# A change to a kernel

A Trainium2 kernel in raw Bass. Each change is traced through the code before it is run; then its result is given, and at the end why.

## The inputs

From the reference program:

~~~python
kernel_name = 'mk_gnn_ffn_d1_gnn_r8_e6b54f'
_drawn_inputs = setup_inputs
def setup_inputs(seed: int=0):
    np.random.seed(seed)
    _w = jnp.asarray
    def _rec_inputs():
        import jax
        import jax.numpy as jnp
        _gk = jax.random.key(seed)
        x = -0.0006008 + 1.001 * jax.random.normal(jax.random.fold_in(_gk, 1), (6250, 256), jnp.float32)
        src = jax.random.randint(jax.random.fold_in(_gk, 2), (100000,), 0, 6250, jnp.int32)
        dst = jax.random.randint(jax.random.fold_in(_gk, 3), (100000,), 0, 6250, jnp.int32)
        _o = jnp.argsort(dst, stable=True)
        src = src[_o]
        dst = dst[_o]
        return (x, src, dst)
    x, src, dst = _rec_inputs()
    def _L0_gnn_setup():
        import jax, jax.numpy as jnp
        import numpy as np
        N_NODES = 1250
        N_EDGES = 40000
        D_IN = 256
        D_OUT = 256
        key = jax.random.key(seed)
        k1, k2, k3, k4 = jax.random.split(key, 4)
        x = jax.random.normal(k1, (N_NODES, D_IN), dtype=jnp.float32)
        edge_index = jax.random.randint(k2, (2, N_EDGES), 0, N_NODES, dtype=jnp.int64)
        weight = jax.random.normal(k3, (2 * D_IN, D_OUT), dtype=jnp.float32) / np.sqrt(2 * D_IN)
        bias = jax.random.normal(k4, (D_OUT,), dtype=jnp.float32)
        return {'x': x, 'edge_index': edge_index, 'weight': weight, 'bias': bias}
    _L0_gnn_all = _L0_gnn_setup()
    _L0_gnn_in = {k: v for k, v in _L0_gnn_all.items() if k in ('weight', 'bias')}
    del _L0_gnn_all
    def _L0_ffn_setup():
        import math
        import jax, jax.numpy as jnp
        import numpy as np
        CAPACITY_FACTOR = 1.25
        key = jax.random.key(seed)
        ks = jax.random.split(key, 5)
        B, L, D, F, E = (8, 1024, 256, 1024, 8)
        h = jax.random.normal(ks[0], (B, L, D), dtype=jnp.float32)
        gate_w = jax.random.normal(ks[1], (D, E), dtype=jnp.float32) * 0.02
        gate_b = jnp.zeros((E,), dtype=jnp.float32)
        w1 = jax.random.normal(ks[2], (E, D, F), dtype=jnp.float32) * (1.0 / math.sqrt(D))
        b1 = jnp.zeros((E, F), dtype=jnp.float32)
        w2 = jax.random.normal(ks[3], (E, F, D), dtype=jnp.float32) * (1.0 / math.sqrt(F))
        b2 = jnp.zeros((E, D), dtype=jnp.float32)
        return {'h': h, 'gate_w': gate_w, 'gate_b': gate_b, 'w1': w1, 'b1': b1, 'w2': w2, 'b2': b2}
    _L0_ffn_all = _L0_ffn_setup()
    _L0_ffn_in = {k: v for k, v in _L0_ffn_all.items() if k in ('gate_w', 'gate_b', 'w1', 'b1', 'w2', 'b2')}
    del _L0_ffn_all
    return {'x': x, 'src': src, 'dst': dst, 'L0_gnn_weight': _L0_gnn_in['weight'], 'L0_gnn_bias': _L0_gnn_in['bias'], 'L0_ffn_gate_w': _L0_ffn_in['gate_w'], 'L0_ffn_gate_b': _L0_ffn_in['gate_b'], 'L0_ffn_w1': _L0_ffn_in['w1'], 'L0_ffn_b1': _L0_ffn_in['b1'], 'L0_ffn_w2': _L0_ffn_in['w2'], 'L0_ffn_b2': _L0_ffn_in['b2']}
def setup_inputs(seed=0):
    import zlib
    import numpy as np
    out = dict(_drawn_inputs(seed))
    spreads = {'L0_ffn_gate_b': (0.0, 0.1), 'L0_ffn_b1': (0.0, 0.8), 'L0_ffn_b2': (0.0, 0.8)}
    factors = {}
    for name, (base, spread) in spreads.items():
        noise = np.random.default_rng([zlib.crc32(name.encode()), seed]).standard_normal(out[name].shape)
        drawn = base * np.exp(spread * noise) if base else spread * noise
        out[name] = jnp.asarray(drawn.astype(out[name].dtype))
    for name, factor in factors.items():
        out[name] = (out[name] * factor).astype(out[name].dtype)
    return out
~~~

## The kernel

This version passes the check below. Parts that the changes do not touch are left out, as marked.

~~~python
import numpy as np
import concourse.bass as bass
from concourse import mybir
from contextlib import ExitStack
FP32 = mybir.dt.float32
BF16 = mybir.dt.bfloat16
I32 = mybir.dt.int32
I16 = mybir.dt.int16
ALU = mybir.AluOpType
ACT = mybir.ActivationFunctionType
AX = mybir.AxisListType.X
P = 128
N = 6250
D = 256
E_EDGES = 100000
NB = -(-N // P)
LAST = N - (NB - 1) * P
TQ = 4
QE = TQ * P
QH = 98
NQ = 2 * QH
QS = 4
FULLQ = E_EDGES // QE
TAIL = E_EDGES - FULLQ * QE
PAD_DST = 16383
XG = 7
XA = 6
LASTA = LAST // 16 * 16
ROWSA = (FULLQ - QH) // 16 * 16
NG = NB // XG
EX = 8
F = 1024
JF = F // P
KD = D // P
CAP = -(-5 * N // (4 * EX))
CH = -(-CAP // P)
SLOTS = CH * P
ROW = 260
C_OFF, C_RSTD, C_GATE, C_NODE = D, D + 1, D + 2, D + 3
EPS = 1e-5
AW = D + 1
TRIPS = NQ // QS
C0 = EX
TABW = 2 * TRIPS + 6
NSLOTS = 2 * TRIPS + EX * CH + 6
RV = EX + 1
DISP_ROWS = EX * SLOTS + P
FAR = 1 << 20
def gnn_moe_layer(nc, x, src, dst, gnn_w, gnn_b, gate_w, gate_b, w1, b1, w2, b2, out):
    ds = bass.ds
    xn_d = nc.dram_tensor("xn_d", (N, D), FP32, kind="Internal").ap()
    disp_d = nc.dram_tensor("disp_d", (DISP_ROWS, ROW), FP32, kind="Internal").ap()
    ctx = ExitStack()
    with ctx:
        def sb(name, shape, dt):
            return ctx.enter_context(nc.sbuf_tensor(name, shape, dt))
        def pb(name, shape):
            return ctx.enter_context(nc.psum_tensor(name, shape, FP32))
        def sem(name):
            return ctx.enter_context(nc.semaphore(name))
        w1_sb = sb("w1_sb", [P, KD, EX * F], FP32)
        w2_sb = sb("w2_sb", [P, JF, EX * D], FP32)
        acc = sb("acc", [P, NB * AW], FP32)
# ... lines 64 to 85 left out
        qtab = sb("qtab", [1, NQ + QS, 2], I16)
# ... lines 87 to 96 left out
        row = sb("row", [P, ROW], FP32)
        slot = sb("slot", [P, 1], I32)
        sm = sb("sm", [P, 32], FP32)
# ... lines 100 to 114 left out
        def carve(flat, at, n):
            return flat[:, at:at + n]
        XW = XG * D
# ... lines 118 to 170 left out
        sel_ready = sem("sel_ready")
        visit_done = sem("visit_done")
        acc_done = sem("acc_done")
# ... lines 174 to 178 left out
        cat_ready = sem("cat_ready")
# ... lines 180 to 185 left out
        stat2_ready = sem("stat2_ready")
        deg_ready = sem("deg_ready")
        ln2_ready = sem("ln2_ready")
# ... lines 189 to 217 left out
        def chunks(t):
            return t - (C0 - 1)
        @block.sync
        def _(sp):
            def load_x(g):
                blocks = XG if g < NG - 1 else XG - 1
                pieces = ((0, 4), (4, XG)) if g == 0 else ((0, blocks),)
                for lo, hi in pieces:
                    sp.dma_start(xin[g][:, lo * D:hi * D].rearrange("p (b d) -> p b d", d=D),
                                 x[ds((g * XG + lo) * P, (hi - lo) * P), :].rearrange("(b p) d -> p b d", p=P)
                                 ).then_inc(xin_rest if lo else xin_in[g], 16)
                if g == NG - 1:
                    for lo, hi in ((0, LASTA), (LASTA, LAST)):
                        sp.dma_start(xin[g][lo:hi, (XG - 1) * D:XG * D], x[(NB - 1) * P + lo:(NB - 1) * P + hi, :]
                                     ).then_inc(xin_in[g], 16)
            def store_xn(g):
                blocks = XG if g < NG - 1 else XG - 1
                sp.dma_start(xn_d[ds(g * (XG * P), blocks * P), :].rearrange("(b p) d -> p b d", p=P),
                             xin[g][:, 0:blocks * D].rearrange("p (b d) -> p b d", d=D)).then_inc(xn_out, 16)
                if g == NG - 1:
                    for lo, hi in ((0, LASTA), (LASTA, LAST)):
                        sp.dma_start(xn_d[(NB - 1) * P + lo:(NB - 1) * P + hi, :],
                                     xin[g][lo:hi, (XG - 1) * D:XG * D]).then_inc(xn_out, 16)
            load_x(0)
            sp.wait_ge(stage_clear, 2)
# ... lines 243 to 249 left out
            def fill_block(i):
                sp.dma_start(disp_d[0:EX * SLOTS, :].rearrange("(e i p) c -> i p e c", p=P, i=CH)[ds(i, 1), :, :, :]
                             .rearrange("i p e c -> p (i e) c"),
                             hid[:, 0:ROW].rearrange("p (a c) -> p a c", a=1).to_broadcast((P, EX, ROW))
                             ).then_inc(fill_out, 16)
# ... lines 255 to 264 left out
            def load_weights(e, half):
                if half == 0:
                    for k in range(KD):
                        sp.dma_start(w1_sb[:, k, ds(e * F, F)],
                                     w1[ds(e, 1), k * P:(k + 1) * P, :].rearrange("e p f -> p (e f)")
                                     ).then_inc(weights_in, 16)
                else:
                    for j in range(0, JF, 4):
                        sp.dma_start(w2_sb[:, j:j + 4, ds(e * D, D)],
                                     w2[ds(e, 1), j * P:(j + 4) * P, :].rearrange("e (j p) f -> p (e j) f", p=P)
                                     ).then_inc(weights_in, 16)
# ... lines 276 to 278 left out
            def next_block(t, known):
                if known is None:
                    sp.load([blk2], ntab[0:1, ds(t, 1)])
                    return sp.snap(sp.snap(blk2, min_val=0, max_val=NB - 2) * P)
                return known * P
            def load_node(t, known=None, rows=P):
                b = next_block(t, known)
                if not (isinstance(t, int) and t == 0):
                    sp.wait_ge(xb_free, t)
                sp.dma_start(xb[0:rows, :], x[ds(b, rows), :]).then_inc(xb_in, 16)
            def load_xs(t):
                sp.sem_inc(sp_turn, 1)
                sp.load(code, ctab[0:1, ds(t, 1), :])
                sp.dma_start(xs[:, :], disp_d[ds(sp.snap(code[0], min_val=0, max_val=EX * SLOTS), P), :]
                             ).then_inc(xs_in, 16)
            def load_ys(t):
                sp.load(code, ctab[0:1, ds(t, 1), :])
                first = sp.snap(code[0], min_val=0, max_val=EX * SLOTS)
                e = sp.snap(code[1], min_val=0, max_val=EX - 1)
                if not isinstance(t, int):
                    sp.wait_ge(res_out, 16 * chunks(t))
                sp.dma_start(ys[:, :], disp_d[ds(first, P), :]).then_inc(ys_in, 16)
                sp.dma_start(b2_b[:, :], b2[ds(e, 1), :].to_broadcast((P, D))).then_inc(ys_in, 16)
            def trip(t, node=True, chunk=True, known=None, rows=P, next_known=None, next_rows=P, next_node=True,
                     weights=False, prev=True):
                if weights:
                    load_weights(t, 0)
                    load_weights(t, 1)
                if node:
                    if known is None:
                        sp.load([blk], ntab[0:1, ds(t, 1)])
                    b = sp.snap(sp.snap(blk, min_val=0, max_val=NB - 2) * P) if known is None else known * P
                    sp.wait_ge(x1_ready, t + 1)
                    sp.dma_start(out[ds(b, rows), :], row[0:rows, 0:D]).then_inc(x1_out, 16)
                    if next_node:
                        load_node(t + 1, next_known, next_rows)
                if chunk:
                    sp.wait_ge(code_ready, chunks(t))
                    sp.wait_ge(xc_ready, chunks(t))
                    if prev:
                        sp.sem_inc(sp_turn, 1)
                        sp.wait_ge(disp_out, 16 * t)
                        sp.wait_ge(x1_out, 16 * t)
                    load_xs(t + 1)
                    load_ys(t)
# ... lines 324 to 361 left out
        def _(pool):
# ... lines 363 to 374 left out
            pool.memset(half3[:, :], 1.5)
            pool.memset(ring[:, :, D:AW], 1.0).then_inc(pool_step, 1)
            pool.wait_ge(pool_step, 1)
            pool.affine_select(out=ident[:, :], in_=ident[:, :], compare_op=ALU.not_equal, fill=1.0,
# ... lines 379 to 412 left out
            def gather(t, k, j):
                if j == 0 and k % 2 == 0:
                    pool.wait_ge(idx_ready, t * 2 + (k // 2 + 1))
                pool.wait_ge(ring_free, (t * QS + k) * TQ + j + 1)
                pool.sem_inc(pool_turn, 1)
                pool.indirect_dma_start(
                    ring[:, (k % 2) * TQ + j, 0:D], None, xn_d[:, :],
                    bass.IndirectOffsetOnAxis(ap=idx[:, k * TQ + j:k * TQ + j + 1], axis=0)
                ).then_inc(gathered[(k % 2) * TQ + j], 16)
            def dispatch(t, rows=P, fill=False):
                pool.wait_ge(x1_out, 16)
                if fill:
                    pool.sem_inc(pool_turn, 1)
                    pool.wait_ge(fill_out, 16 * (t + 1))
                    pool.sem_inc(pool_turn, 1)
                pool.wait_ge(row_ready, t + 1)
                pool.sem_inc(pool_turn, 1)
                pool.indirect_dma_start(
                    disp_d[:, :], bass.IndirectOffsetOnAxis(ap=slot[0:rows, 0:1], axis=0), sent[0:rows, :], None,
                    bounds_check=EX * SLOTS - 1, oob_is_err=False).then_inc(disp_out, 16)
            def results(t):
                pool.wait_ge(res_ready, chunks(t))
                pool.sem_inc(pool_turn, 1)
                pool.indirect_dma_start(
                    out[:, :], bass.IndirectOffsetOnAxis(ap=node_i[:, 0:1], axis=0), ys[:, 0:D], None,
                    bounds_check=N - 1, oob_is_err=False).then_inc(res_out, 16)
            def quad(t, k):
                for j in range(TQ):
                    gather(t, k, j)
            def scatters(t, prev=True, chunk=True, rows=P, fill=False):
                if prev:
                    dispatch(t, rows, fill)
                if chunk:
                    results(t)
# ... lines 447 to 476 left out
        def _(act):
            def rsqrt_start(to, of, tmp, plus=0.0):
                act.activation(tmp, of, ACT.Ln, bias=plus)
                act.drain()
                return act.activation(to, tmp, ACT.Exp, scale=-0.5)
            act.preload_act_table_set("natural_log_exp_and_others")
            act.wait_ge(consts, 1)
            def rstd_start(first, groups):
                lo, hi = first * XG, (first + groups) * XG
                act.wait_ge(var1_ready, first + groups)
                rsqrt_start(nt1[:, lo:hi], mv1[:, 2 * lo + 1:2 * hi:2], ln1[:, lo:hi], eps_t[:, :]
                            ).then_inc(ln1_ready, 1)
# ... lines 489 to 505 left out
            def gather_rows(t, half):
                act.activation(idx[:, half * 2 * TQ:(half + 1) * 2 * TQ].rearrange("p (q j) -> p q j", j=TQ),
                               src_t[:, ds(t * QS + half * 2, 2), :], ACT.Copy).then_inc(idx_ready, 1)
            gather_rows(0, 0)
            act.wait_ge(valid_ready, 1)
            blk = act.alloc_register("node_block")
            code = [act.alloc_register(n) for n in ("chunk_row", "chunk_expert")]
            last, end, t_reg = (act.alloc_register(n) for n in ("last_node_slot", "chunk_end", "slot"))
            def prepare_node(t, known=None):
                if known is None:
                    act.load([blk], ntab[0:1, ds(t, 1)])
                    known = act.snap(blk, min_val=0, max_val=NB - 2)
                act.wait_ge(xb_in, 16 * (t + 1))
                act.wait_ge(deg_ready, t + 1)
                act.activation(cat[:, 0:D], xb[:, :], ACT.Identity, scale=rstd1[:, ds(known, 1)],
                               bias=off1[:, ds(known, 1)])
                act.activation(cat[:, D:2 * D], acc[:, ds(known * AW, D)], ACT.Identity, scale=sm[:, 21:22]
                               ).then_inc(cat_ready, 1)
            def late_trip(t, node=True, prev=True, next_node=True, next_known=None):
                c = chunks(t)
                if prev:
# ... lines 527 to 549 left out
            def chunk_rows(c):
                act.wait_ge(xs_in, 16 * c)
                act.activation(hid[:, 0:D], xs[:, 0:D], ACT.Identity, scale=xs[:, C_RSTD:C_RSTD + 1],
                               bias=xs[:, C_OFF:C_OFF + 1]).then_inc(xc_ready, 1)
            def out_bias(c):
                act.wait_ge(ys_in, 32 * c)
                act.activation(b2_b[:, :], b2_b[:, :], ACT.Identity, scale=ys[:, C_GATE:C_GATE + 1]
                               ).then_inc(bias_ready, 1)
            def exponent(t):
                act.wait_ge(logit_ready, t + 1)
                act.activation(g8[:, 1, :], g8[:, 0, :], ACT.Exp, scale=-1.0, bias=sm[:, 16:17],
                               accum_out=sm[:, 17:18])
                if not isinstance(t, int):
                    act.wait_ge(disp_out, 16 * t)
                act.activation(sent[:, :], row[:, :], ACT.Copy).then_inc(exp_ready, 1)
            def row_norm(t):
                act.wait_ge(z_ready, t + 1)
# ... lines 567 to 578 left out
            def hidden(c, h):
                act.wait_ge(hid_ps, 2 * c - 1 + h)
                act.activation(hid[:, h * 512:(h + 1) * 512], ps_h[:, h * 512:(h + 1) * 512],
                               ACT.Copy).then_inc(hid_ready, 1)
            def relus(c, e):
                for h in range(2):
                    act.wait_ge(hidt_ps, 2 * c - 1 + h)
                    for j in range(h * 4, h * 4 + 4):
                        done = act.activation(hid_t[:, j, :], ps_t[:, j, :], ACT.Relu,
                                              bias=b1_t[:, ds(e * JF + j, 1)])
                    done.then_inc(hidt_ready, 1)
            def next_row(t):
                act.wait_ge(var2_ready, t + 1)
                rsqrt_start(sm[:, 12:13], sm[:, 9:10], sm[:, 11:12], eps_t[:, :]).then_inc(ln2_ready, 1)
                act.wait_ge(stat2_ready, t + 1)
                act.activation(xl[:, :], row[:, 0:D], ACT.Identity, scale=row[:, C_RSTD:C_RSTD + 1],
                               bias=row[:, C_OFF:C_OFF + 1]).then_inc(xl_ready, 1)
            def trip(t, chunk=True, next_known=None):
                c = chunks(t)
                act.wait_ge(xl_ps, t + 1)
                act.activation(cat_t[:, 0:KD, :], ps_a[:, 0:KD, :], ACT.Copy).then_inc(xlt_ready, 1)
                gather_rows(t, 1)
                if chunk:
                    chunk_rows(c)
                    act.load(code, ctab[0:1, ds(t, 1), :])
                    e = act.snap(code[1], min_val=0, max_val=EX - 1)
                act.wait_ge(cat_ps, t + 1)
                act.activation(cat_t[:, :, :], ps_a[:, :, :], ACT.Copy).then_inc(catt_ready, 1)
                if chunk:
                    act.wait_ge(xc_ps, c)
                    act.activation(xc_t, ps_t[:, 0:KD, :], ACT.Copy).then_inc(xct_ready, 1)
                    out_bias(c)
                exponent(t)
                row_norm(t)
                if chunk:
                    hidden(c, 0)
                act.wait_ge(count_ps, t + 1)
                gather_rows(t + 1, 0)
                if chunk:
                    hidden(c, 1)
                    relus(c, e)
                next_row(t)
                prepare_node(t + 1, next_known)
# ... lines 622 to 646 left out
        def _(pe):
# ... lines 648 to 679 left out
            def visit(t, k, s, final, between=()):
                ps = ps_q[s]
                for j in range(TQ):
                    pe.wait_ge(gathered[(k % 2) * TQ + j], 16 * (2 * t + k // 2 + 1))
                    mm = pe.matmul(ps[:, 0:AW], sel[:, s, j, :], ring[:, (k % 2) * TQ + j, 0:AW],
                                   start=(j == 0), stop=(j == TQ - 1), skip_group_check=True)
                    if final:
                        mm.then_inc(ring_free, 1)
                    if j == TQ - 1:
                        if final:
                            mm = pe.matmul(ps[:, AW + 1:AW + 2], ones[:, :], ones[:, 0:1], start=True, stop=True,
                                           skip_group_check=True)
                        mm.then_inc(visit_done, 1)
                    if j < len(between):
                        between[j]()
            def quad(t, k, between):
                pe.reg_mov(b, ends_of[0])
                with pe.While(lambda: pe.snap(b) < pe.snap(ends_of[1])):
                    pe.wait_ge(sel_ready, pe.snap(n) + 1)
                    pe.wait_ge(acc_done, pe.snap(n) + 2)
                    visit(t, k, (k + 1) % 2, False)
                    pe.reg_add(n, n, 1)
                    pe.reg_add(b, b, 1)
                pe.wait_ge(sel_ready, pe.snap(n) + 1)
                pe.wait_ge(acc_done, pe.snap(n) + 1)
                visit(t, k, k % 2, True, between)
                pe.reg_add(n, n, 1)
            def trip(t, quads=True, node=True, prev=True, chunk=True, rows=P):
                c = chunks(t)
                expert = []
                def load_expert():
                    pe.load(code, ctab[0:1, ds(t, 1), :])
                    expert.append(pe.snap(code[1], min_val=0, max_val=EX - 1))
                def load_quad(k):
                    pe.load(ends_of, qtab[0:1, ds(t * QS + k, 1), :])
                def cat_transposes():
                    pe.wait_ge(cat_ready, t + 1)
                    for k in range(2 * KD):
                        last_ = pe.transpose(ps_a[:, k, :], cat[:, k * P:(k + 1) * P], ident[:, :])
                    last_.then_inc(cat_ps, 1)
                def xc_transposes():
                    pe.wait_ge(xc_ready, c)
                    for k in range(KD):
                        last_ = pe.transpose(ps_t[:, k, :], hid[:, k * P:(k + 1) * P], ident[:, :])
                    last_.then_inc(xc_ps, 1)
                def linear(h):
                    if h == 0:
                        pe.wait_ge(catt_ready, t + 1)
                    for k in (2 * h, 2 * h + 1):
                        last_ = pe.matmul(ps_a[:, 0:KD, :], cat_t[:, k, :], gw_sb[:, k, :],
                                          start=(k == 0), stop=(k == 2 * KD - 1))
                    if h == 1:
                        last_.then_inc(z_ready, 1)
                def up(h):
                    if h == 0:
                        pe.wait_ge(xct_ready, c)
                    for k in range(KD):
                        last_ = pe.matmul(ps_h[:, h * 512:(h + 1) * 512], xc_t[:, k, :],
                                          w1_sb[:, k, ds(expert[0] * F + h * 512, 512)],
                                          start=(k == 0), stop=(k == KD - 1))
                    last_.then_inc(hid_ps, 1)
                def hid_transposes(h):
                    pe.wait_ge(hid_ready, 2 * c - 1 + h)
                    for j in range(h * 4, h * 4 + 4):
                        last_ = pe.transpose(ps_t[:, j, :], hid[:, j * P:(j + 1) * P], ident[:, :])
                    last_.then_inc(hidt_ps, 1)
                def down(js):
                    for j in js:
                        if j == 0:
                            pe.wait_ge(y_read, c)
                            if prev:
                                pe.wait_ge(count_read, t + 1)
                        if j % 4 == 0:
                            pe.wait_ge(hidt_ready, 2 * c - 1 + j // 4)
                        last_ = pe.matmul(ps_b[:, 0:D], hid_t[:, j, :], w2_sb[:, j, ds(expert[0] * D, D)],
                                          start=(j == 0), stop=(j == JF - 1))
                    if js[-1] == JF - 1:
                        last_.then_inc(y_ready, 1)
                def xl_transposes():
                    pe.wait_ge(xl_ready, t + 1)
                    for k in range(KD):
                        last_ = pe.transpose(ps_a[:, k, :], xl[:, k * P:(k + 1) * P], ident[:, :])
                    last_.then_inc(xl_ps, 1)
                def gate():
                    pe.wait_ge(xlt_ready, t + 1)
                    for k in range(KD):
                        last_ = pe.matmul(ps_b[:, D + 2 * EX:D + 3 * EX], cat_t[:, k, :], gatew_sb[:, k, :],
                                          start=(k == 0), stop=(k == KD - 1))
                    last_.then_inc(logit_ps, 1)
                def counts():
                    pe.wait_ge(hot_ready, t + 1)
                    if chunk:
                        pe.wait_ge(y_read, c)
                    pe.matmul(ps_b[:, D:D + EX], tri[0:rows, :], hot[0:rows, :], start=True, stop=True)
                    pe.matmul(ps_b[:, D + EX:D + 2 * EX], ones[0:rows, :], hot[0:rows, :],
                              start=True, stop=True).then_inc(count_ps, 1)
                def steps(*parts_):
                    def run():
                        for on, f, *args in parts_:
                            if on:
                                f(*args)
                    return run
# ... lines 782 to 809 left out
            with pe.Fori(C0, TRIPS) as t:
                trip(t)
            pe.load([last], ends[0:1, 0:1])
            pe.reg_mov(t_reg, TRIPS)
            with pe.While(lambda: pe.snap(t_reg) < pe.snap(last) + 1):
                trip(pe.snap(t_reg, min_val=0, max_val=TABW - 2), quads=False)
                pe.reg_add(t_reg, t_reg, 1)
            trip(pe.snap(t_reg, min_val=0, max_val=TABW - 1), quads=False, node=False, rows=LAST)
            pe.reg_add(t_reg, t_reg, 1)
            pe.wait_ge(ends_ready, 1)
            pe.load([end], ends[0:1, 1:2])
            with pe.While(lambda: pe.snap(t_reg) < pe.snap(end)):
                trip(pe.snap(t_reg, min_val=0, max_val=NSLOTS - 1), quads=False, node=False, prev=False)
                pe.reg_add(t_reg, t_reg, 1)
        @block.vector
        def _(dve):
            def half_newton(v, r, to):
                dve.scalar_tensor_tensor(out=to, in0=v, scalar=r, in1=r, op0=ALU.mult, op1=ALU.mult)
                dve.drain()
                return dve.tensor_scalar(to, to, -0.5, 1.5, ALU.mult, ALU.add)
            dve.sem_inc(acc_done, 1)
            def edge_lists():
                dve.memset(src_t[:, NQ:NQ + 3, :], 0)
                dve.memset(dst_t[:, NQ:NQ + 3, :], PAD_DST)
                dve.memset(ps_q[1][:, 0:AW], 0.0)
                dve.wait_ge(stage_f, 1)
                rows = dst_f[0:QH, :].rearrange("p (h e) -> p h e", h=2)
                dve.tensor_reduce(qmm[0:QH, 0:2], rows, AX, ALU.min)
                dve.tensor_reduce(qmm[0:QH, 2:4], rows, AX, ALU.max)
                dve.drain()
                dve.tensor_scalar(qmm[0:QH, :], qmm[0:QH, :], float(N - 1), None, ALU.min)
                dve.drain()
                dve.tensor_copy(qmi[0:QH, :], qmm[0:QH, :])
                dve.drain()
                dve.tensor_scalar(qmi[0:QH, :], qmi[0:QH, :], 7, None, ALU.logical_shift_right)
                dve.drain()
                dve.tensor_copy(qmf[0:QH, :], qmi[0:QH, :]).then_inc(qblocks, 1)
            def quad_table():
                dve.wait_ge(qrow, 1)
                dve.memset(qtab[0:1, NQ:NQ + QS, :], 0)
                dve.tensor_copy(qtab[0:1, 0:NQ, :].rearrange("o q m -> o m q"),
                                ps_b[0:1, 0:4 * QH].rearrange("o (m q) -> o m q", m=2)).then_inc(qtab_ready, 1)
            def slot_tables():
                count, ta, tb, tc = tabs
                dve.memset(ta[:, :], float(NB))
                dve.drain()
                dve.tensor_reduce(ta[:, 0:TRIPS], ps_b[0:1, 0:NQ].rearrange("o (u k) -> o u k", k=QS), AX, ALU.min)
                dve.drain()
                cur, other = ta, tb
                step = 1
                while step < TRIPS:
                    dve.tensor_tensor(other[:, 0:TABW - step], cur[:, 0:TABW - step], cur[:, step:TABW],
                                      ALU.min)
                    dve.tensor_copy(other[:, TABW - step:TABW], cur[:, TABW - step:TABW])
                    dve.drain()
                    cur, other = other, cur
                    step *= 2
                dve.memset(tc[:, 0:2], 0.0)
                dve.tensor_copy(tc[:, 2:TABW], cur[:, 1:TABW - 1])
                dve.drain()
                dve.tensor_tensor(ta[:, 0:TABW], tc[:, 0:TABW], count[:, 0:TABW], ALU.subtract)
                dve.drain()
                cur, other = ta, tb
                step = 1
                while step < TABW:
                    dve.tensor_tensor(other[:, step:TABW], cur[:, step:TABW], cur[:, 0:TABW - step], ALU.min)
                    dve.tensor_copy(other[:, 0:step], cur[:, 0:step])
                    dve.drain()
                    cur, other = other, cur
                    step *= 2
                dve.memset(other[:, 0:1], 0.0)
                dve.tensor_tensor(other[:, 1:TABW], cur[:, 0:TABW - 1], count[:, 0:TABW - 1], ALU.add)
                dve.drain()
                dve.tensor_copy(ntab[:, :], other[:, 0:TABW])
                dve.tensor_scalar(last_f[:, :], other[:, TRIPS + 1:TRIPS + 2], -1.0, float(TRIPS + NB), ALU.mult, ALU.add)
                dve.tensor_tensor(tc[:, 0:TABW - 1], other[:, 1:TABW], other[:, 0:TABW - 1], ALU.subtract)
                dve.memset(tc[:, TABW - 1:TABW], 0.0)
                dve.drain().then_inc(vrow, 1)
                dve.tensor_copy(ends[:, 0:1], last_f[:, :]).then_inc(qtab_ready, 1)
                dve.wait_ge(valid_ps, 1)
                dve.memset(valid[:, 0:1], 0.0)
                dve.tensor_copy(valid[:, 1:TABW], ps_b[:, 0:TABW - 1])
                dve.drain()
                dve.memset(ps_b[:, 0:D], 0.0)
                dve.memset(ps_a[:, :, :], 0.0)
                dve.drain().then_inc(valid_ready, 1)
# ... lines 896 to 909 left out
            def rstds(first, groups):
# ... lines 911 to 921 left out
                dve.scalar_tensor_tensor(out=off1[:, lo:hi], in0=mean, scalar=-1.0, in1=rstd1[:, lo:hi],
                                         op0=ALU.mult, op1=ALU.mult).then_inc(rstd_ready, 1)
            def normal(g):
                for b in range(XA, XG):
                    c = g * XG + b
                    xn = dve.tensor_scalar(xin[g][:, b * D:(b + 1) * D], xin[g][:, b * D:(b + 1) * D],
                                           mv1[:, 2 * c:2 * c + 1], rstd1[:, c:c + 1], ALU.subtract, ALU.mult)
                xn.then_inc(xn_dve, 1)
# ... lines 930 to 946 left out
            dve.wait_ge(edges_copied, 5)
            def select(q, s, b):
                dve.scalar_tensor_tensor(
                    out=sel[:, s, :, :], in0=lane[:, :].rearrange("p (j m) -> p j m", j=1).to_broadcast((P, TQ, P)),
                    scalar=block0[:, ds(b, 1)],
                    in1=dst_t[:, ds(q, 1), :].rearrange("p q j -> p (q j)").rearrange("p (j m) -> p j m", m=1)
                    .to_broadcast((P, TQ, P)),
                    op0=ALU.add, op1=ALU.is_equal).then_inc(sel_ready, 1)
            def add(s, b):
                to = acc[:, ds(b * AW, AW)]
                dve.tensor_tensor(to, to, ps_q[s][:, 0:AW], ALU.add).then_inc(acc_done, 1)
            n = dve.alloc_register("visits")
            b = dve.alloc_register("visit_block")
            pending = dve.alloc_register("pending_block")
            ends_of = [dve.alloc_register("first_block"), dve.alloc_register("last_block")]
            dve.reg_mov(n, 0)
            dve.reg_mov(pending, 0)
            slot_tables()
            dve.drain()
            blk = dve.alloc_register("node_block")
            last, end, t_reg = (dve.alloc_register(m) for m in ("last_node_slot", "chunk_end", "slot"))
            def select_quad(t, k):
                dve.reg_mov(b, ends_of[0])
                with dve.While(lambda: dve.snap(b) < dve.snap(ends_of[1])):
                    to = dve.snap(b, min_val=0, max_val=NB - 1)
                    q = dve.snap(t * QS + k, min_val=0, max_val=NQ)
                    dve.drain()
                    dve.wait_ge(visit_done, dve.snap(n) + 2)
                    select(q, (k + 1) % 2, to)
                    add((k + 1) % 2, dve.snap(pending, min_val=0, max_val=NB - 1))
                    dve.reg_mov(pending, b)
                    dve.reg_add(n, n, 1)
                    dve.reg_add(b, b, 1)
                to = dve.snap(b, min_val=0, max_val=NB - 1)
                q = dve.snap(t * QS + k, min_val=0, max_val=NQ)
                dve.drain()
                dve.wait_ge(visit_done, dve.snap(n) + 1)
                select(q, k % 2, to)
                dve.load(ends_of, qtab[0:1, ds(t * QS + k + 1, 1), :])
            def add_last(t, k):
                dve.wait_ge(visit_done, dve.snap(n) + 2)
                add((k + 1) % 2, dve.snap(pending, min_val=0, max_val=NB - 1))
                dve.reg_mov(pending, b)
                dve.reg_add(n, n, 1)
            def block_of(t, known):
                if known is None:
                    dve.load([blk], ntab[0:1, ds(t, 1)])
                    return dve.snap(blk, min_val=0, max_val=NB - 2)
                return known
            def prepare_node(t, known=None):
                c = block_of(t, known)
                dve.tensor_scalar(sm[:, 21:22], acc[:, ds(c * AW + D, 1)], 1.0, None, ALU.max)
                dve.drain()
                dve.reciprocal(sm[:, 21:22], sm[:, 21:22]).then_inc(deg_ready, 1)
            def chains(*steps):
                steps = [list(c) for c in steps if c]
                for r in range(max([len(c) for c in steps], default=0)):
                    if r:
                        dve.drain()
                    for c in steps:
                        if r < len(c):
                            c[r]()
            def nothing():
                pass
            def finish_row(t):
                def s0():
                    dve.wait_ge(count_ps, t + 1)
                    dve.tensor_tensor(g8[:, 6, :], ps_b[:, D:D + EX], seen[:, :], ALU.add)
                    dve.tensor_scalar(sm[:, 24:25], sm[:, 19:20], float(-SLOTS), float((EX + RV) * SLOTS - 1),
                                      ALU.mult, ALU.add)
                def s1():
                    dve.tensor_tensor(g8[:, 6, :], g8[:, 6, :], hot[:, :], ALU.mult)
                    dve.tensor_tensor(seen[:, :], ps_b[:, D + EX:D + 2 * EX], seen[:, :], ALU.add
                                      ).then_inc(count_read, 1)
                def s2():
                    dve.tensor_reduce(sm[:, 22:23], g8[:, 6, :], AX, ALU.max)
                    dve.wait_ge(exp_ready, t + 1)
                    dve.reciprocal(sent[:, C_GATE:C_GATE + 1], sm[:, 17:18])
                def s3():
                    dve.tensor_scalar(sm[:, 23:24], sm[:, 22:23], float(CAP), float(EX * SLOTS), ALU.is_gt, ALU.mult)
                    dve.tensor_tensor(sm[:, 24:25], sm[:, 22:23], sm[:, 24:25], ALU.add)
                def s4():
                    dve.tensor_tensor(slot[:, :], sm[:, 23:24], sm[:, 24:25], ALU.add).then_inc(row_ready, 1)
                return [s0, s1, s2, s3, s4]
            def new_row(t, known):
                def s0():
                    dve.wait_ge(norm_ready, t + 1)
                    dve.wait_ge(exp_ready, t + 1)
                    dve.wait_ge(x1_out, 16 * (t + 1))
                    dve.scalar_tensor_tensor(out=row[:, 0:D], in0=ps_a[:, 0:KD, :].rearrange("p k d -> p (k d)"),
                                             scalar=sm[:, 6:7], in1=xb[:, :],
                                             op0=ALU.mult, op1=ALU.add).then_inc(xb_free, 1)
                    dve.tensor_copy(row[:, C_NODE:C_NODE + 1], node_id[:, ds(known, 1)])
                def s1():
                    dve.tensor_tensor(row[:, 0:D], row[:, 0:D], gb_sb[:, :], ALU.add).then_inc(x1_ready, 1)
                def s2():
                    dve.bn_stats(bn[:, :], row[:, 0:D])
                def s3():
                    dve.bn_aggr(sm[:, 8:10], bn[:, :]).then_inc(var2_ready, 1)
                def s4():
                    dve.tensor_scalar(sm[:, 10:11], sm[:, 9:10], EPS, None, ALU.add)
                return [s0, s1, s2, s3, s4]
            def normalise_row(t):
                dve.drain()
                dve.wait_ge(ln2_ready, t + 1)
                half_newton(sm[:, 10:11], sm[:, 12:13], sm[:, 13:14])
                dve.tensor_scalar(sm[:, 14:15], sm[:, 8:9], sm[:, 12:13], -1.0, ALU.mult, ALU.mult)
                dve.drain()
                dve.tensor_tensor(row[:, C_RSTD:C_RSTD + 1], sm[:, 13:14], sm[:, 12:13], ALU.mult)
                dve.tensor_tensor(row[:, C_OFF:C_OFF + 1], sm[:, 13:14], sm[:, 14:15], ALU.mult)
                dve.drain().then_inc(stat2_ready, 1)
            def route(t):
                def s0():
                    dve.wait_ge(logit_ps, t + 1)
                    dve.scalar_tensor_tensor(out=g8[:, 0, :], in0=ps_b[:, D + 2 * EX:D + 3 * EX], scalar=-1.0,
                                             in1=gateb_sb[:, :], op0=ALU.mult, op1=ALU.subtract)
                def s1():
                    dve.tensor_reduce(sm[:, 16:17], g8[:, 0, :], AX, ALU.min).then_inc(logit_ready, 1)
                def s2():
                    dve.scalar_tensor_tensor(out=g8[:, 3, :], in0=g8[:, 0, :], scalar=sm[:, 16:17],
                                             in1=rev9[:, :], op0=ALU.is_equal, op1=ALU.mult)
                def s3():
                    dve.tensor_reduce(sm[:, 25:26], g8[:, 3, :], AX, ALU.max)
                def s4():
                    dve.tensor_scalar(hot[:, :], rev9[:, :], sm[:, 25:26], valid[:, ds(t, 1)],
                                      ALU.is_equal, ALU.mult).then_inc(hot_ready, 1)
                    dve.tensor_scalar(sm[:, 19:20], sm[:, 25:26], valid[:, ds(t, 1)], None, ALU.mult)
                return [s0, s1, s2, s3, s4]
            def choose(t, whole=True):
                least = float(P) if whole else 1.0
                have, cand, hit, take, full = (g8[0:1, r, :] for r in (4, 5, 4, 7, 7))
                def s0():
                    dve.scalar_tensor_tensor(out=have, in0=seen[0:1, :], scalar=float(CAP), in1=taken[:, :],
                                             op0=ALU.min, op1=ALU.subtract)
                    if whole:
                        dve.tensor_scalar(full, seen[0:1, :], float(CAP), float(P - 1), ALU.is_ge, ALU.mult)
                def top_up():
                    dve.tensor_tensor(have, have, full, ALU.add)
                def s1():
                    dve.scalar_tensor_tensor(out=cand, in0=have, scalar=least, in1=rev[0:1, :],
                                             op0=ALU.is_ge, op1=ALU.mult)
                def s2():
                    dve.tensor_reduce(sm[0:1, 27:28], cand, AX, ALU.max)
                def s3():
                    dve.tensor_scalar(hit, rev[0:1, :], sm[0:1, 27:28], None, ALU.is_equal)
                    dve.tensor_scalar(sm[0:1, 28:29], sm[0:1, 27:28], 1.0, -1.0, ALU.max, ALU.mult)
                def s4():
                    dve.tensor_tensor(take, hit, taken[:, :], ALU.mult)
                    dve.tensor_scalar(ctab[0:1, ds(t + 1, 1), 1], sm[0:1, 28:29], float(EX), None, ALU.add)
                def s5():
                    dve.tensor_reduce(sm[0:1, 29:30], take, AX, ALU.max)
                    dve.scalar_tensor_tensor(out=taken[:, :], in0=hit, scalar=float(P), in1=taken[:, :],
                                             op0=ALU.mult, op1=ALU.add)
                def s6():
                    dve.scalar_tensor_tensor(out=sm[0:1, 30:31], in0=sm[0:1, 27:28], scalar=float(-SLOTS),
                                             in1=sm[0:1, 29:30], op0=ALU.mult, op1=ALU.add)
                def s7():
                    dve.tensor_scalar(ctab[0:1, ds(t + 1, 1), 0], sm[0:1, 30:31], float(EX * SLOTS), None, ALU.add)
                def s8():
                    dve.sem_inc(code_ready, 1)
                return [s0] + ([top_up] if whole else []) + [s1, s2, s3, s4, s5, s6, s7, s8]
            def result(t, node):
                c = chunks(t)
                y, keep, lim = b2_b, cat[:, 0:D], cat[:, D:2 * D]
                def s0():
                    if node:
                        dve.wait_ge(cat_ps, t + 1)
                    dve.wait_ge(y_ready, c)
                    dve.wait_ge(bias_ready, c)
                    dve.scalar_tensor_tensor(out=y[:, :], in0=ps_b[:, 0:D], scalar=ys[:, C_GATE:C_GATE + 1],
                                             in1=b2_b[:, :], op0=ALU.mult, op1=ALU.add).then_inc(y_read, 1)
                def s2():
                    dve.tensor_scalar(lim, y[:, :], -1e4, 1e4, ALU.max, ALU.min)
                    dve.tensor_tensor(keep, y[:, :], y[:, :], ALU.is_equal)
                def s3():
                    dve.tensor_tensor(lim, lim, keep, ALU.mult)
                def s4():
                    dve.tensor_scalar(keep.bitcast(I32), y[:, :], 0.0, 0.0, ALU.mult, ALU.is_equal)
                def s5():
                    dve.copy_predicated(lim, keep.bitcast(I32), y[:, :])
                    dve.tensor_copy(node_i[:, :], ys[:, C_NODE:C_NODE + 1])
                def s6():
                    dve.tensor_tensor(ys[:, 0:D], lim, ys[:, 0:D], ALU.add)
                def s7():
                    dve.sem_inc(res_ready, 1)
                return [s0, s2, s3, s4, s5, s6, s7]
            def trip(t, known=None, quads=True, node=True, prev=True, chunk=True, next_node=True, next_known=None):
                if known is None:
                    known = dve.snap(blk, min_val=0, max_val=NB - 2)
                if quads:
                    dve.wait_ge(cat_ready, t + 1)
                    add_last(t, 0)
                    select_quad(t, 1)
                    chains(route(t))
                    add_last(t, 1)
                    select_quad(t, 2)
                    if chunk:
                        chains(result(t, node))
                    add_last(t, 2)
                    select_quad(t, 3)
                    chains(new_row(t, known), choose(t) if chunk else [], [nothing] + finish_row(t))
                    add_last(t, 3)
                    normalise_row(t)
                    select_quad(t + 1, 0)
                    prepare_node(t + 1, next_known)
                else:
                    chains(route(t) if prev else [], choose(t, whole=prev) if chunk else [])
                    chains(result(t, node) if chunk else [], finish_row(t) if prev else [])
                    chains(new_row(t, known) if node else [])
                    if node:
                        normalise_row(t)
                        if next_node:
                            prepare_node(t + 1, next_known)
            dve.wait_ge(const_in, 16 * 4)
            prepare_node(0)
            dve.load(ends_of, qtab[0:1, 0:1, :])
            select_quad(dve.snap(n), 0)
            with dve.Fori(0, C0) as t:
                trip(t, chunk=False)
            with dve.Fori(C0, TRIPS) as t:
                trip(t)
            dve.drain()
            dve.wait_ge(visit_done, dve.snap(n) + 2)
            add((NQ - 1) % 2, dve.snap(pending, min_val=0, max_val=NB - 1))
            dve.drain()
            dve.load([last], ends[0:1, 0:1])
            dve.reg_mov(t_reg, TRIPS)
            with dve.While(lambda: dve.snap(t_reg) + 1 < dve.snap(last)):
                trip(dve.snap(t_reg, min_val=TRIPS, max_val=TABW - 4), quads=False)
                dve.reg_add(t_reg, t_reg, 1)
            trip(dve.snap(t_reg, min_val=TRIPS, max_val=TABW - 4), quads=False, next_known=NB - 1)
            dve.reg_add(t_reg, t_reg, 1)
            trip(dve.snap(t_reg, min_val=TRIPS, max_val=TABW - 3), known=NB - 1, quads=False, next_node=False)
# ... lines 1180 to 1206 left out
_INS = ["x", "src", "dst", "L0_gnn_weight", "L0_gnn_bias", "L0_ffn_gate_w", "L0_ffn_gate_b",
        "L0_ffn_w1", "L0_ffn_b1", "L0_ffn_w2", "L0_ffn_b2"]
def kernel(**inputs):
# ... lines 1210 to 1213 left out
    for name in _INS:
        a = np.ascontiguousarray(inputs[name])
        arrays[f"in_{name}"] = a
        args.append(nc.dram_tensor(f"in_{name}", a.shape, mybir.dt.from_np(a.dtype), kind="ExternalInput").ap())
    args.append(nc.dram_tensor("out_0", (N, D), FP32, kind="ExternalOutput").ap())
# ... lines 1219 to 1222 left out
~~~

## The check

Each version is built for the chip and then run in the instruction-level simulator with its race detector on. The run must end, and the outputs must be finite and agree with the reference within bounds. A version can fail by a data race, a semaphore race, a deadlock, NaN or inf, wrong values, a read of memory that it has not written, or a refusal by the build. The simulator fills memory that was never written with NaN and refuses most reads of bytes that still belong to an earlier tile.

## Change 1, to the kernel above

~~~diff
--- before.py
+++ after.py
@@ -695,7 +695,7 @@
             def quad(t, k, between):
                 pe.reg_mov(b, ends_of[0])
                 with pe.While(lambda: pe.snap(b) < pe.snap(ends_of[1])):
-                    pe.wait_ge(sel_ready, pe.snap(n) + 1)
+                    pe.wait_ge(sel_ready, pe.snap(n) + 2)
                     pe.wait_ge(acc_done, pe.snap(n) + 2)
                     visit(t, k, (k + 1) % 2, False)
                     pe.reg_add(n, n, 1)
@@ -823,10 +823,6 @@
                 pe.reg_add(t_reg, t_reg, 1)
         @block.vector
         def _(dve):
-            def half_newton(v, r, to):
-                dve.scalar_tensor_tensor(out=to, in0=v, scalar=r, in1=r, op0=ALU.mult, op1=ALU.mult)
-                dve.drain()
-                return dve.tensor_scalar(to, to, -0.5, 1.5, ALU.mult, ALU.add)
             dve.sem_inc(acc_done, 1)
             def edge_lists():
                 dve.memset(src_t[:, NQ:NQ + 3, :], 0)
@@ -958,16 +954,17 @@
             n = dve.alloc_register("visits")
             b = dve.alloc_register("visit_block")
             pending = dve.alloc_register("pending_block")
-            ends_of = [dve.alloc_register("first_block"), dve.alloc_register("last_block")]
+            ends_of = [[dve.alloc_register(f"first_block{i}"), dve.alloc_register(f"last_block{i}")] for i in range(2)]
             dve.reg_mov(n, 0)
             dve.reg_mov(pending, 0)
             slot_tables()
             dve.drain()
             blk = dve.alloc_register("node_block")
             last, end, t_reg = (dve.alloc_register(m) for m in ("last_node_slot", "chunk_end", "slot"))
-            def select_quad(t, k):
-                dve.reg_mov(b, ends_of[0])
-                with dve.While(lambda: dve.snap(b) < dve.snap(ends_of[1])):
+            def turn(t, k):
+                lo, hi = ends_of[k % 2]
+                dve.reg_mov(b, lo)
+                with dve.While(lambda: dve.snap(b) < dve.snap(hi)):
                     to = dve.snap(b, min_val=0, max_val=NB - 1)
                     q = dve.snap(t * QS + k, min_val=0, max_val=NQ)
                     dve.drain()
@@ -977,17 +974,14 @@
                     dve.reg_mov(pending, b)
                     dve.reg_add(n, n, 1)
                     dve.reg_add(b, b, 1)
-                to = dve.snap(b, min_val=0, max_val=NB - 1)
-                q = dve.snap(t * QS + k, min_val=0, max_val=NQ)
-                dve.drain()
-                dve.wait_ge(visit_done, dve.snap(n) + 1)
-                select(q, k % 2, to)
-                dve.load(ends_of, qtab[0:1, ds(t * QS + k + 1, 1), :])
-            def add_last(t, k):
+                dve.drain()
                 dve.wait_ge(visit_done, dve.snap(n) + 2)
                 add((k + 1) % 2, dve.snap(pending, min_val=0, max_val=NB - 1))
                 dve.reg_mov(pending, b)
                 dve.reg_add(n, n, 1)
+                select(dve.snap(t * QS + k + 1, min_val=0, max_val=NQ), (k + 1) % 2,
+                       dve.snap(ends_of[(k + 1) % 2][1], min_val=0, max_val=NB - 1))
+                dve.load(ends_of[k % 2], qtab[0:1, ds(t * QS + k + 2, 1), :])
             def block_of(t, known):
                 if known is None:
                     dve.load([blk], ntab[0:1, ds(t, 1)])
@@ -995,9 +989,11 @@
                 return known
             def prepare_node(t, known=None):
                 c = block_of(t, known)
-                dve.tensor_scalar(sm[:, 21:22], acc[:, ds(c * AW + D, 1)], 1.0, None, ALU.max)
-                dve.drain()
-                dve.reciprocal(sm[:, 21:22], sm[:, 21:22]).then_inc(deg_ready, 1)
+                def s0():
+                    dve.tensor_scalar(sm[:, 21:22], acc[:, ds(c * AW + D, 1)], 1.0, None, ALU.max)
+                def s1():
+                    dve.reciprocal(sm[:, 21:22], sm[:, 21:22]).then_inc(deg_ready, 1)
+                return [s0, s1]
             def chains(*steps):
                 steps = [list(c) for c in steps if c]
                 for r in range(max([len(c) for c in steps], default=0)):
@@ -1047,14 +1043,18 @@
                     dve.tensor_scalar(sm[:, 10:11], sm[:, 9:10], EPS, None, ALU.add)
                 return [s0, s1, s2, s3, s4]
             def normalise_row(t):
-                dve.drain()
-                dve.wait_ge(ln2_ready, t + 1)
-                half_newton(sm[:, 10:11], sm[:, 12:13], sm[:, 13:14])
-                dve.tensor_scalar(sm[:, 14:15], sm[:, 8:9], sm[:, 12:13], -1.0, ALU.mult, ALU.mult)
-                dve.drain()
-                dve.tensor_tensor(row[:, C_RSTD:C_RSTD + 1], sm[:, 13:14], sm[:, 12:13], ALU.mult)
-                dve.tensor_tensor(row[:, C_OFF:C_OFF + 1], sm[:, 13:14], sm[:, 14:15], ALU.mult)
-                dve.drain().then_inc(stat2_ready, 1)
+                def s0():
+                    dve.wait_ge(ln2_ready, t + 1)
+                    dve.scalar_tensor_tensor(out=sm[:, 13:14], in0=sm[:, 10:11], scalar=sm[:, 12:13],
+                                             in1=sm[:, 12:13], op0=ALU.mult, op1=ALU.mult)
+                    dve.tensor_scalar(sm[:, 14:15], sm[:, 8:9], sm[:, 12:13], -1.0, ALU.mult, ALU.mult)
+                def s1():
+                    dve.tensor_scalar(sm[:, 13:14], sm[:, 13:14], -0.5, 1.5, ALU.mult, ALU.add)
+                def s2():
+                    dve.tensor_tensor(row[:, C_RSTD:C_RSTD + 1], sm[:, 13:14], sm[:, 12:13], ALU.mult)
+                    dve.tensor_tensor(row[:, C_OFF:C_OFF + 1], sm[:, 13:14], sm[:, 14:15], ALU.mult
+                                      ).then_inc(stat2_ready, 1)
+                return [s0, s1, s2]
             def route(t):
                 def s0():
                     dve.wait_ge(logit_ps, t + 1)
@@ -1135,32 +1135,29 @@
                     known = dve.snap(blk, min_val=0, max_val=NB - 2)
                 if quads:
                     dve.wait_ge(cat_ready, t + 1)
-                    add_last(t, 0)
-                    select_quad(t, 1)
+                    turn(t, 0)
                     chains(route(t))
-                    add_last(t, 1)
-                    select_quad(t, 2)
+                    turn(t, 1)
                     if chunk:
                         chains(result(t, node))
-                    add_last(t, 2)
-                    select_quad(t, 3)
+                    turn(t, 2)
                     chains(new_row(t, known), choose(t) if chunk else [], [nothing] + finish_row(t))
-                    add_last(t, 3)
-                    normalise_row(t)
-                    select_quad(t + 1, 0)
-                    prepare_node(t + 1, next_known)
+                    turn(t, 3)
+                    chains(prepare_node(t + 1, next_known), normalise_row(t))
                 else:
                     chains(route(t) if prev else [], choose(t, whole=prev) if chunk else [])
                     chains(result(t, node) if chunk else [], finish_row(t) if prev else [])
                     chains(new_row(t, known) if node else [])
                     if node:
-                        normalise_row(t)
+                        dve.drain()
+                        chains(normalise_row(t))
                         if next_node:
-                            prepare_node(t + 1, next_known)
+                            chains(prepare_node(t + 1, next_known))
             dve.wait_ge(const_in, 16 * 4)
-            prepare_node(0)
-            dve.load(ends_of, qtab[0:1, 0:1, :])
-            select_quad(dve.snap(n), 0)
+            chains(prepare_node(0))
+            for i in range(2):
+                dve.load(ends_of[i], qtab[0:1, i:i + 1, :])
+            select(dve.snap(n), 0, dve.snap(ends_of[0][1], min_val=0, max_val=NB - 1))
             with dve.Fori(0, C0) as t:
                 trip(t, chunk=False)
             with dve.Fori(C0, TRIPS) as t:
~~~

### Trace

1. Hunks in diff order.
 - PE `quad`: the loop's wait on `sel_ready` goes from n+1 to n+2.
 - `half_newton` is removed.
 - `ends_of` on DVE becomes two register pairs.
 - `select_quad` and `add_last` become `turn`, which touches `sel`, `acc`, `ps_q`, `sel_ready`, `acc_done`, `visit_done`, `qtab`.
 - `prepare_node` becomes a two-step list (`sm[21]`, `acc`, `deg_ready`).
 - `normalise_row` becomes a three-step list (`sm[10:15]`, `row`, `stat2_ready`).
 - `trip` and the prologue are reordered around these.

2. Select counts. The prologue issues one `select` for quad 0's closing visit, so `sel_ready` is 1. In `turn(t, k)` each loop pass selects an extra visit after that prefetched one. For extra visit n the total is n earlier selects, plus the prefetched one, plus this one: n+2. That is the new PE wait. The closing visit waits for n+1, and its matrix is already included. With n=0 and no extra visit, PE needs 1 and has 1. The counts agree.

3. Is `sel` overwritten while PE reads it? The tail of `turn` writes `sel[(k+1)%2]` after `dve.wait_ge(visit_done, dve.snap(n) + 2)`. The initial value of `visit_done` lies in lines left out. The passing code uses the same threshold before adding visit n-1, so it means that visit n-1 is complete. That visit was the last reader of slot (k+1)%2, be it the previous quad's closing visit or an extra one. The closing visit of quad k uses k%2. The wait closes this.

4. `acc_done` starts at 1. Extra visit n waits for n+2, so n+1 adds are done, including visit n-1 from the same PSUM slot. The closing visit waits for n+1, so visits through n-2 are added, the last users of slot k%2. The ordering holds.

5. Registers. Pair k%2 is reloaded at the end of `turn(t, k)` with quad 4t+k+2, while turn k+1 uses the other pair. The first trip loads quads 0 and 1, then 2 and 3. The last trip, t=48, k=3, loads index 197; `qtab` has 200 rows and 196 to 199 are zeroed. The last select is quad 196, inside the padded `dst_t`. After the loops the tail add takes slot 195%2=1 with `pending` as the last block, which matches.

6. Is `half_newton` still called? Its printed use is in `normalise_row`, now inlined. `rstds` is partly left out. There the columns are lo:hi, wider than the [P,1] `scalar=r` the helper needs, so the printed context does not point to a call. The inline version keeps the formula: v·r·r, then ·(-0.5)+1.5.

7. `normalise_row` inputs. `sm[10:11]` comes from `new_row` s4, and `dve.drain()` in `turn(t, 3)` lies between. The late branch has an explicit `dve.drain()`. Rounds s0, s1 and s2 are separated by the drains of `chains`. `stat2_ready` now rides on the second write to `row`. The Trainium skill's PSUM page states that the VectorE queue is strict FIFO, and that updates attached to an engine instruction fire on its completion. The earlier `C_RSTD` write precedes it in that queue, though FIFO alone is a weaker statement than a drain. ACT's `exponent` covers `sm[17]` by the later copy in the same manner. This is a minor doubt, not the main one.

8. Wait cycles. DVE s0 waits for `ln2_ready` before `deg_ready` is raised. ACT `next_row` raises `ln2_ready`, waits for `stat2_ready`, and only then does `prepare_node` wait for `deg_ready`. No cycle there.
 Extra visits of quad 1 are now selected after `route`, those of quad 2 after `result`, those of quad 3 after `new_row` and `finish_row`. So PE must issue `gate` before quad 1's extra visits, `xc_transposes` before quad 2's, and `counts` and `linear` before quad 3's. The placement in `between` is left out, so this stays a possible hang that cannot be decided. A cycle would also need a quad with an extra visit, which comes at a block border, near edge 2048 for the first one, so after trip 0 or at its very end.

9. Reads of `acc`. Removed order: `add_last(t, 3)`, then `normalise_row`, which began with `dve.drain()`, then `select_quad(t + 1, 0)` with another drain, then `prepare_node`. New order at the end of a trip: in `turn(t, 3)`, `dve.drain()`, wait, `add(0, pending)`, `select(...)`, `dve.load`. Next comes `chains(prepare_node(t + 1, ...), normalise_row(t))`. `chains` drains only `if r:`, so round 0 starts with none. Its first op is `dve.tensor_scalar(sm[:, 21:22], acc[:, ds(c * AW + D, 1)], ...)`. What orders that read after the add? Between them stand only a select with no dependence on `acc`, and register loads. No wait on `acc_done` exists on DVE.

10. Can the two addresses coincide? A valid slot's block lies below every block of trips from t on, by `tc[:, 2:TABW]` taken from `cur[:, 1:TABW - 1]`, so valid slots are disjoint. Invalid slots are not. `tc[:, 0:2]` is 0, so after the subtract and prefix min, cur[0] = -count[0], and ntab[1] = cur[0] + count[0] = 0. At t=0 `prepare_node(1)` therefore has c=0 and reads column 256 of `acc`. `turn(0, 3)` adds quad 2's closing visit. Its edges 1024 to 1535 of the sorted list are in block 0, because 128 nodes receive about 2048 edges. `add` writes columns 0 to 256 of `acc`. The column is the same on all 128 partitions.

11. Is queue order enough? The vector engine page says that program order and the pipeline flush do not make a same-engine read-after-write safe. It also reports that one intervening DVE op removed staleness in its measurement, and the select is such an op. That is a timing observation, not a drain or semaphore. The printed code drains between successive adds into `acc` although a select stands between them too. The value itself is harmless, since slot 1 is invalid and its row is overwritten later. So a failure would be a reported race, not wrong numbers.

12. Remaining places. The `deg_ready` increment follows a `chains` drain, so ACT's read of `acc` comes after the add. The wait on `cat_ready` at t+1 now precedes all adds of the trip. Late trips call `chains(prepare_node(...))` with no recent add. All operands are forms already legal here.

13. Weighing. Counts, slots, registers and bounds hold. The undrained `add` then `tensor_scalar` on block 0's degree column occurs in trip 0 on every schedule. The possible PE/DVE cycle depends on unseen placement. The forecast is a data race on `acc`, with a pass possible if one intervening vector instruction is accepted as ordering.

Verdict before the run: it fails with a data race (chance of passing: 40 in 100).

### Result

The version failed with a data race.

~~~text
RaceCondition: Single-core race (core 0)
READ(acc) without proper synchronization with prior op WRITE(acc) which is DVE instruction #214, but this READ is only synchronized with DVE instructions through #213.
Prior Instruction I-4015 : DVE TensorTensor out=[dt.float32@acc_set:R[DVE_tmp_4020][[12593, 128], [1, 257]]] in=[dt.float32@acc_set:R[DVE_tmp_4020][[12593, 128], [1, 257]], dt.float32@ps_q0_set:[[512, 128], [1, 257]]] op=AluOpType.add  update:S[acc_done]++1
Current Instruction I-4053 : DVE TensorScalarPtr out=[dt.float32@sm_set+21:[[32, 128], [1, 1]]] in=[dt.float32@acc_set:R[DVE_tmp_4060][[12593, 128], [1, 1]], 1] op0=AluOpType.max reverse0=False op1=AluOpType.bypass reverse1=False apply_transpose=False is_tensor_scalar_addr=False is_scalar_tensor_tensor=False is_tensor_tensor_scan=False negate_second_output=False 
~~~

## Trying a fix

Step 9 found it: WRITE(acc) #214, I-4015, is the `add` of `turn(t, 3)` from `ps_q0`, and I-4053 is the degree read in `prepare_node`. Its synchronization stops at #213. The repair delays that read one round, behind the drain that `chains` already issues.

~~~diff
--- before.py
+++ after.py
@@ -1144,5 +1144,5 @@
                     chains(new_row(t, known), choose(t) if chunk else [], [nothing] + finish_row(t))
                     turn(t, 3)
-                    chains(prepare_node(t + 1, next_known), normalise_row(t))
+                    chains([nothing] + prepare_node(t + 1, next_known), normalise_row(t))
                 else:
                     chains(route(t) if prev else [], choose(t, whole=prev) if chunk else [])
~~~

The round 1 drain now stands between `add` and the degree read, and the round 2 drain before `reciprocal`. The read also follows the `ln2_ready` wait, but ACT raises that before waiting for `deg_ready`, so no new cycle appears. The late branch reads `acc` after explicit drains. The remaining risk is a hang that the race hid: extra visits now wait behind `route`, `result` and `new_row`, and the PE placement is left out. Chance of passing: 80 in 100.

The patched version passed the check.

The run confirms that the reported race is gone and that the run ends with outputs in bounds; the patched version was not run on a chip. The patch cures the fault: a drain of `chains` now stands between the tail `add` and the degree read. It gives up the read's place in round 0; the read now comes after the wait on `ln2_ready`, as `deg_ready` already did in change 1, and `deg_ready` moves one round later. No other printed line had to change for the check to pass.

## Why change 1 failed

The rule comes from the message and the vector engine page of the Trainium skill: program order on DVE does not order a read after a write. In the passing kernel the drain that opened `normalise_row` and the one in `select_quad(t + 1, 0)` did. By that page one intervening DVE op removed the staleness in its measurement, and `select` is one, so harm on a chip is unlikely; not run.

The trace in hindsight. The forecast was right; steps 9 and 10 decided it. The arithmetic of step 10 recounts: `ntab[1]` = 0 whatever `count[0]` is, quad 2 holds edges 1024 to 1535, and the add covers columns 0 to 256. Step 5 has one slip: the prologue, not the first trip, loads quads 0 and 1, and trip 0 then loads 2 to 5; its bounds are unaffected.

Step 11's doubt is settled: the checker does not take an intervening `select` as ordering. Step 6's doubt is settled, since the version was built and ran as far as the race. Step 8's possible cycle rested on the left-out placement in `between`; the patched version keeps the order of turns and ends, so it does not occur in that run. Step 7's doubt about `stat2_ready` stands unchanged in the patched version and is not reported there. Step 3 inferred the initial `visit_done` from the passing code.

To carry over. When inline vector steps are turned into a list whose runner drains only between rounds, check what the first round reads against the last undrained write before it, and list the drains that the removed blocks held.
